# A change to a kernel

A Trainium2 kernel in raw Bass. Each change is traced through the code before it is run; then its result is given, and at the end why.

## The inputs

From the reference program:

~~~python
kernel_name = 'mk_seq_postln_d2_jaxref_r8_9c2f17'
~~~

The reference program's inputs, by name, type and shape:

~~~text
L0_attn_hidden_states: float32 [4, 512, 256]
L0_attn_Wq: float32 [2048, 256]
L0_attn_bq: float32 [2048]
L0_attn_Wk: float32 [512, 256]
L0_attn_bk: float32 [512]
L0_attn_Wv: float32 [512, 256]
L0_attn_bv: float32 [512]
L0_attn_Wo: float32 [256, 2048]
L0_ffn_select_weight: float32 [8, 256, 8]
L0_ffn_select_mean_diff: float32 [8, 256]
L0_ffn_imp_center: float32 [8]
L0_ffn_imp_slope: float32 [8]
L0_ffn_lora_update: float32 [8, 256, 8]
L0_ffn_lora_degen: float32 [8, 256, 8]
L0_ffn_bias_w: float32 [8, 256]
L0_ffn_debias_w: float32 [8, 256]
L1_attn_Wq: float32 [256, 256]
L1_attn_Wk: float32 [256, 256]
L1_attn_Wv: float32 [256, 256]
L1_attn_Wo: float32 [256, 256]
L1_attn_bo: float32 [256]
L1_ffn_G: float32 [256, 8]
L1_ffn_gate_w: float32 [8, 32, 256]
L1_ffn_up_w: float32 [8, 32, 256]
L1_ffn_down_w: float32 [8, 256, 32]
L1_ffn_lora_A: float32 [8, 16, 256]
L1_ffn_lora_B: float32 [8, 256, 16]
~~~

## The kernel

This version passes the check below. Parts that the changes do not touch are left out, as marked.

~~~python
from contextlib import ExitStack
import concourse.bass as bass
from concourse import mybir
F32 = mybir.dt.float32
F32R = mybir.dt.float32r
ALU = mybir.AluOpType
ACT = mybir.ActivationFunctionType
AX = mybir.AxisListType
P = 128
B, T, D = 4, 512, 256
KD = D // P
NT = T // P
# ... lines 13 to 19 left out
U0 = E0 * R0 + E0
Z_MIN = -85.0
H1, DH1 = 16, 16
SCALE1 = DH1 ** -0.5
ROWS_S = 3 * DH1
ROWS_ST = ROWS_S + 2
# ... lines 26 to 31 stand in the diff
WB = E1 * F1
W1 = WA + WB + E1
def tile(x, b, t):
    return x[:, NT * b + t, :] if isinstance(b, int) else x[:, bass.ds(NT * b + t, 1), :].rearrange("p o n -> p (o n)")
# ... lines 36 to 43 left out
def at_least(eng, sem, value):
    if not isinstance(value, int) or value > 0:
        eng.wait_ge(sem, value)
# ... lines 47 to 50 left out
        self.eng, self.sem, self.base, self.n = eng, sem, each * b, 0
# ... lines 52 to 66 left out
def layer0_attention(nc, a, kept):
    with ExitStack() as ctx:
        def sb(name, shape, dt=F32):
            return ctx.enter_context(nc.sbuf_tensor(name, [P] + shape, dt))
        def ps(name):
            return ctx.enter_context(nc.psum_tensor(name, [P, 512], F32))
        def sem(name):
            return ctx.enter_context(nc.semaphore(name))
        xs, stats = kept.xs, kept.stats
        wkv_hi, wkv_lo = kept.wkv[:, 0], kept.wkv[:, 1]
        wq_hi, wq_lo = sb("wq_hi", [KD, H0 * DH0], F32R), sb("wq_lo", [KD, H0 * DH0], F32R)
        wo = sb("wo0", [H0, D])
# ... lines 79 to 189 left out
        def _(pe):
            def key_value(b, t):
                tok = slice(t * P, (t + 1) * P)
# ... lines 193 to 264 left out
            def project(b, n):
# ... lines 266 to 273 left out
                for t in range(NT):
                    tok = slice(t * P, (t + 1) * P)
# ... lines 276 to 385 left out
        def _(dve):
# ... lines 387 to 431 left out
            def invert_tokens(b, half_, i):
                dve.wait_ge(den_ready, 2 * b + half_ + 1)
                tok = slice(i * T // 2, (i + 1) * T // 2)
# ... lines 435 to 512 left out
def update_attention_experts(nc, a, kept, out):
    with ExitStack() as ctx:
        def sb(name, shape, dt=F32, parts=P):
            return ctx.enter_context(nc.sbuf_tensor(name, [parts] + shape, dt))
        def sem(name):
            return ctx.enter_context(nc.semaphore(name))
        xs, stats = kept.xs, kept.stats
        ident, ones, fw, md, slope, center, rank = kept.consts.values()
# ... lines 521 to 523 left out
        wo, bo = sb("wo1", [2, D]), sb("bo", [D])
        win_hi, win_lo = sb("win_hi", [KD, W1], F32R), sb("win_lo", [KD, W1], F32R)
        down1 = sb("down1", [3, D])
# ... lines 527 to 535 left out
        hm = sb("hm", [NT, U0])
        hmT = sb("hmT", [T], parts=U0)
# ... lines 538 to 546 left out
        ctT, rsum, cx = sb("ctT", [T]), sb("rsum", [NT, 4]), sb("cx", [NT, D])
        xk = sb("xk", [2, NT, D])
        x3T_hi, x3T_lo = sb("x3T_hi", [KD, T], F32R), sb("x3T_lo", [KD, T], F32R)
        th, sg, uw = sb("th", [2, E1 * F1]), sb("sg", [E1 * F1]), sb("uw", [E1 * F1])
        hid = sb("hid", [NT, 3 * P])
        turned = sb("turned", [3, T])
        hidT = turned
# ... lines 554 to 560 left out
                  "rstd": sb(f"ln{i}_rstd", [NT])} for i in (2, 3, 4)}
        side = [ctx.enter_context(nc.psum_tensor(f"side{i}", [P, 512], F32)) for i in range(2)]
        side_k = [x[:, :].rearrange("p (k n) -> p k n", k=KD) for x in side]
        side_t = side_k
        bank_s = [ctx.enter_context(nc.psum_tensor(f"bank_s{i}", [P, 512], F32)) for i in range(2)]
        bank_st = [ctx.enter_context(nc.psum_tensor(f"bank_st{i}", [P, 512], F32)) for i in range(2)]
# ... lines 567 to 569 left out
        tile_banks = tuple(bank[:, 0:D] for bank in bank_s + bank_st)
# ... lines 571 to 576 left out
        half_ready, zeros_ready, v_ones_ready, k_ones_in = sem("half_ready"), sem("zeros_ready"), sem("v_ones_ready"), sem("k_ones_in")
        fprod_ready, fsum_done, fconst_ready = sem("fprod_ready"), sem("fsum_done"), sem("fconst_ready")
        rstd1_ready, x1_ready = sem("rstd1_ready"), sem("x1_ready")
# ... lines 580 to 582 left out
        hmT_done, hmT_ready, up_done, r2_ready = sem("hmT_done"), sem("hmT_ready"), sem("up_done"), sem("r2_ready")
        bn_ready, merge_step, var_ready, rstd_ready, shift_ready, x_ready = (
            {i: sem(f"ln{i}_{n}_ready") for i in (2, 3, 4)} for n in ("bn", "merge", "var", "rstd", "shift", "x"))
# ... lines 586 to 593 left out
        ct_ready, ctT_done, rsum_ready, cx_ready = sem("ct_ready"), sem("ctT_done"), sem("rsum_ready"), sem("cx_ready")
        wo_done, r3_ready = sem("wo_done"), sem("r3_ready")
        x3T_done, x3T_hi_ready, x3T_lo_ready = sem("x3T_done"), sem("x3T_hi_ready"), sem("x3T_lo_ready")
        up_in_done, gate_in_done = sem("up_in_done"), sem("gate_in_done")
        th_ready, uw_ready, sg_ready, hid_ready = sem("th_ready"), sem("uw_ready"), sem("sg_ready"), sem("hid_ready")
        lgT_done, lgT_ready, lg_done = sem("lgT_done"), sem("lgT_ready"), sem("lg_done")
        route_step, rel_ready, re_ready, w_ready = sem("route_step"), sem("rel_ready"), sem("re_ready"), sem("w_ready")
# ... lines 601 to 606 stand in the diff
        def _(sp):
            def load_stack(b, i):
                half_, keys = divmod(i, 2)
                stack = ks if keys else qs
                base = ROW_TILE * half_
                hi_rows, lo_row = ((0, DH1), 2 * DH1) if keys else ((0, 2 * DH1), DH1)
                def rows_out(src, row):
                    sp.dma_start(stack[base + row:base + row + DH1, b % 2, :, :].bitcast(F32),
                                 src[:, i % 2, :].bitcast(F32)).then_inc(stack_in[half_], 16)
                at_least(sp, st_done, 64 * (b - 1))
                sp.wait_ge(qk_hi_ready, 4 * b + i + 1)
                for row in hi_rows:
                    rows_out(qk_hi, row)
                sp.wait_ge(qk_lo_ready, 4 * b + i + 1)
                rows_out(qk_lo, lo_row)
            def shift(b, g):
                sp.wait_ge(sh_ready, 4 * b + g + 1)
                heads = slice(4 * (g % 2), 4 * (g % 2) + 4)
                for i in range(2):
                    row = ROW_TILE * (g // 2) + ROWS_S + i
                    sp.dma_start(qs[row:row + 1, b % 2, heads, :].bitcast(F32), sh[4 * i:4 * i + 4, :].bitcast(F32)).then_inc(shift_in, 16)
            def store(b):
                sp.wait_ge(x_ready[4], NT * (b + 1))
                sp.dma_start(out.rearrange("b (c p h) d -> b p c (h d)", p=P, h=2)[b],
                             xk[:, b % 2, :, :].rearrange("p (c h) d -> p c (h d)", h=2)).then_inc(stored, 16)
            def body(b):
                shift(b, 1)
                if b + 1 < B:
                    load_stack(b + 1, 0)
# ... lines 636 to 643 left out
                if b + 1 < B:
                    shift(b + 1, 0)
            for dst, name in CONSTS:
                sp.dma_start(whole(dst), a[name]).then_inc(consts_in, 16)
            sp.dma_start(down1[:, :, :], a["down1"]).then_inc(stored, 16)
            sp.wait_ge(ones_row_ready, 1)
            for half_ in range(2):
                row = ROW_TILE * half_ + ROWS_S
                sp.dma_start(ks[row:row + 2, :, :, :].rearrange("p a h (c m) -> p (a h c) m", m=P).bitcast(F32),
                             ones_row[:, :].rearrange("p (o m) -> p o m", o=1).broadcast_to([2, H1 * NT, P]).bitcast(F32)).then_inc(k_ones_in, 16)
# ... lines 654 to 658 left out
            store(B - 2)
            for c in range(2):
                sp.wait_ge(x_ready[4], NT * (B - 1) + 2 * (c + 1))
                sp.dma_start(out[B - 1, c * 2 * P:(c + 1) * 2 * P].rearrange("(p h) d -> p (h d)", h=2),
                             xk[:, (B - 1) % 2, 2 * c:2 * c + 2, :].rearrange("p h d -> p (h d)")).then_inc(stored, 16)
            sp.wait_ge(stored, 16 * (B + 2))
        @block.gpsimd
        def _(pool):
            def rstd(i, b):
                pool.wait_ge(var_ready[i], b + 1)
                pool.tensor_tensor(ln[i]["rstd"][:, :], ln[i]["var"][:, :], half[:, 0:NT], ALU.pow).then_inc(rstd_ready[i], 1)
                pool.wait_ge(rstd_ready[i], b + 1)
                pool.tensor_tensor(ln[i]["shift"][:, :], ln[i]["mean_neg"][:, :], ln[i]["rstd"][:, :], ALU.mult).then_inc(shift_ready[i], 1)
            def hidden_update(b):
                pool.wait_ge(gate_ready, b + 1)
                for t in range(NT):
                    pool.tensor_tensor(hm[:, t, 0:E0 * R0].rearrange("p (n r) -> p n r", r=R0),
                                       pr[:, t, E0 * S0:E0 * (S0 + R0)].rearrange("p (n r) -> p n r", r=R0),
                                       over_last(hm[:, t, E0 * R0:U0], R0), ALU.mult).then_inc(hm_ready, 1)
            def keep_x2(b):
                pool.wait_ge(x2T_done, 2 * (b + 1))
                pool.tensor_tensor(tiles(xs, b), xf[:, :, :], over_tiles(bo[:, :]), ALU.add).then_inc(x2_kept, 1)
            def body(b):
                if b + 1 < B:
                    rstd(2, b + 1)
                if b > 0:
                    rstd(3, b - 1)
                if b + 1 < B:
                    keep_x2(b + 1)
                if b > 1:
# ... lines 689 to 712 stand in the diff
        def _(pe):
            last_read = {}
            def take(bank):
                if bank in last_read:
                    pe.wait_ge(*last_read[bank])
            def turn(src, done, ready, b, i):
                pe.wait_ge(ready, NT * b + 2 * i + 2)
# ... lines 720 to 723 left out
                mm.then_inc(done, 1)
# ... lines 725 to 727 left out
            def select(b, i):
                pe.wait_ge(x1T_ready, 2 * b + i + 1)
                take(i)
                for t in range(2):
                    tok = (2 * i + t) * P
                    for k in range(KD):
                        mm = pe.matmul(side_t[i][:, t, 0:W0], x1T[:, k, tok:tok + P], fw[:, k, :], start=k == 0, stop=k == KD - 1)
                mm.then_inc(pr_done, 1)
# ... lines 736 to 746 stand in the diff
                for t in range(2):
                    tok = (2 * i + t) * P
                    mm = pe.matmul(side_t[i][:, t, :], hmT[:, tok:tok + P], down0[:, :], start=True, stop=True)
# ... lines 750 to 754 left out
            def query_key(b, i):
                pe.wait_ge(x2T_lo_ready, 2 * (b + 1))
                take(i % 2)
                first = (i % 2) * D + (i // 2) * P
# ... lines 759 to 766 left out
            def value(b, i):
                pe.wait_ge(x2T_lo_ready, 2 * (b + 1))
                take(i)
                for t in range(2):
                    tok = slice((2 * i + t) * P, (2 * i + t + 1) * P)
# ... lines 772 to 778 left out
            def heads_of(h, rows_):
                first = ROW_TILE * (h // (H1 // 2))
                return slice(first, first + rows_), h % (H1 // 2)
            def score(b, h, t):
                if h % 8 == 0 and t == 0:
                    pe.wait_ge(stack_in[h // 8], 16 * STACK_DMAS * (b + 1))
                u = 4 * h + t
                at_least(pe, max_ready, 64 * b + u - 1)
                part, slot = heads_of(h, ROWS_S)
                pe.matmul(bank_s[u % 2][:, :], qs[part, b % 2, slot, t * P:(t + 1) * P], ks[part, b % 2, slot, :],
                          start=True, stop=True).then_inc(s_done, 1)
            def turn_max(b, g):
                pe.wait_ge(nmax_lo_ready, 4 * b + g + 1)
                take("t")
                for t in range(NT):
                    mm = pe.transpose(bank_t[0:8, t * P:(t + 1) * P], nmax_parts[:, t, :].bitcast(F32), ident[:, :])
                mm.then_inc(maxT_done, 1)
                last_read["t"] = (sh_ready, 4 * b + g + 1)
            def turned_score(b, s, j):
# ... lines 798 to 802 left out
                part, slot = heads_of(h, ROWS_ST)
                pe.matmul(bank_st[u % 2][:, :], ks[part, b % 2, slot, kt * P:(kt + 1) * P], qs[part, b % 2, slot, :],
                          start=True, stop=True).then_inc(st_done, 1)
            def context(b, s):
                g, kt = divmod(s, 4)
                if s == 0:
                    pe.wait_ge(v_ready, 2 * (b + 1))
                    pe.wait_ge(v_ones_ready, 1)
# ... lines 811 to 817 left out
            def turn_context(b, g):
                pe.wait_ge(ct_ready, 4 * b + g + 1)
                take("t")
                for t in range(NT):
# ... lines 822 to 838 stand in the diff
            def route(b):
                pe.wait_ge(x3T_lo_ready, 2 * (b + 1))
                take("t")
# ... lines 842 to 853 left out
            def expert_part(b, t, cols, bank, done):
                tok = slice(t * P, (t + 1) * P)
# ... lines 856 to 860 left out
                mm.then_inc(done, 1)
            def expert_up(b, t):
                take(0)
                expert_part(b, t, slice(WA, WA + WB), side[0], up_in_done)
                last_read[0] = (uw_ready, NT * b + t + 1)
            def expert_gate(b, t):
                take(1)
                expert_part(b, t, slice(0, WA), side[1], gate_in_done)
# ... lines 869 to 904 stand in the diff
                        update(b + 1, n)
                    if n in (2, 3) and back2:
                        expert_out(b - 2, n - 2)
                    if n in (4, 5) and back:
                        out_project(b - 1, n - 4)
                    if n in (6, 7) and more:
                        turn_x2(b + 1, n - 6)
                    if n in (8, 9) and more:
                        query_key(b + 1, n - 8)
# ... lines 914 to 937 stand in the diff
                    if n in (11, 19):
# ... lines 939 to 945 stand in the diff
            pe.wait_ge(kept.consts_in, 16 * len(kept.consts))
# ... lines 947 to 956 left out
            turn_hm(0)
            for i in range(2):
                update(0, i)
            for i in range(2):
# ... lines 961 to 967 stand in the diff
            for i in range(2):
# ... lines 969 to 991 stand in the diff
            expert_gate(B - 1, 0)
            expert_up(B - 1, 0)
            turn_logits(B - 1)
            for t in range(1, NT):
                if t == NT - 1:
                    pe.wait_ge(rel_ready, B)
                expert_part(B - 1, t, slice(WA, WA + WB), last_banks[t][1], up_in_done)
# ... lines 999 to 1006 stand in the diff
                act.wait_ge(shift_ready[i], b + 1)
                for t in ts:
                    act.activation(x[:, t, :], x[:, t, :], ACT.Identity, bias=ln[i]["shift"][:, t:t + 1],
                                   scale=ln[i]["rstd"][:, t:t + 1]).then_inc(x_ready[i], 1)
            def x1T_out(b, i):
                act.wait_ge(x1T_done, 2 * b + i + 1)
                act.activation(x1T[:, :, half_tokens(i)], side_k[i], ACT.Copy).then_inc(x1T_ready, 1)
            def squares(b, ts):
                act.wait_ge(x1_ready, NT * (b + 1))
                at_least(act, hm_ready, NT * b)
                for t in ts:
                    act.activation(squared[:, t, :], xf[:, t, :], ACT.Square, accum_out=ssq[:, t:t + 1]).then_inc(ssq_ready, 1)
            def gate_exp(b):
                act.wait_ge(zc_ready, b + 1)
# ... lines 1021 to 1027 stand in the diff
            def qk_out(b, i):
                act.wait_ge(qk_done, 4 * b + i + 1)
                at_least(act, stack_in[1 - i // 2], 16 * STACK_DMAS * (b + i // 2))
                act.activation(qk_hi[:, i % 2, :], side[i % 2][:, :], ACT.Copy).then_inc(qk_hi_ready, 1)
            def value_out(b, i):
                act.wait_ge(v_ones_ready, 1)
                at_least(act, pv_done, SUBS * (b - 1))
                act.wait_ge(vp_done, 2 * b + i + 1)
                act.activation(v[:, b % 2, half_tiles(i), :, 0:DH1], side[i][:, :].rearrange("p (t h d) -> p t h d", t=2, d=DH1),
                               ACT.Copy).then_inc(v_ready, 1)
# ... lines 1038 to 1048 left out
            def context_out(b, g):
                act.wait_ge(pv_done, SUBS * b + 4 * g + 4)
                at_least(act, ctT_done, 4 * b + g)
                act.activation(ctT[:, :], bank_c[:, :], ACT.Copy).then_inc(ct_ready, 1)
            def x3T_out(b, i):
                act.wait_ge(x3T_done, 2 * b + i + 1)
                act.activation(x3T_hi[:, :, half_tokens(i)], side_k[i], ACT.Copy).then_inc(x3T_hi_ready, 1)
            def tanh(b, t, bank=side[1]):
                act.wait_ge(gate_in_done, NT * b + t + 1)
                at_least(act, sg_ready, NT * b + t - 1)
                act.activation(th[:, t % 2, :], bank[:, 0:E1 * F1], ACT.Tanh, scale=0.5).then_inc(th_ready, 1)
            def lgT_out(b):
                act.wait_ge(lgT_done, b + 1)
                act.activation(lgT, bank_t[0:E1, :], ACT.Copy).then_inc(lgT_ready, 1)
            def route_exp(b):
                act.wait_ge(rel_ready, b + 1)
# ... lines 1065 to 1078 stand in the diff
                    if n in (6, 7) and more:
                        x2T_out(b + 1, n - 6)
                    if n in (8, 9) and more:
                        qk_out(b + 1, n - 8)
                    if n in (8, 16, 24):
                        context_out(b, n // 8 - 1)
                    if n == 9 and back:
                        normalize(3, b - 1, xk[:, (b - 1) % 2])
                    if n in (10, 11) and back:
                        x3T_out(b - 1, n - 10)
# ... lines 1089 to 1117 stand in the diff
                x1T_out(0, i)
            squares(0, range(NT))
            for i, n0, n1, hi in ((0, 0, KD * 3 * D, wqkv_hi), (1, KD * 3 * D, KD * (3 * D + W1), win_hi)):
                act.wait_ge(raw_in[i], 16)
                act.activation(hi[:, :, :].rearrange("p k n -> p (k n)"), raw[:, n0:n1], ACT.Copy).then_inc(w_hi_ready, 1)
            gate_exp(0)
            hmT_out(0)
# ... lines 1125 to 1131 stand in the diff
            for i in range(2):
# ... lines 1133 to 1145 stand in the diff
            lgT_out(B - 1)
            route_exp(B - 1)
            for t in range(NT):
                tanh(B - 1, t, last_banks[t][0])
# ... lines 1150 to 1153 left out
        def _(dve):
            def normalize_x1(b, ts=range(NT)):
                at_least(dve, x2_kept, b)
                for t in ts:
                    dve.tensor_scalar(xf[:, t, :], tile(xs, b, t), tile(stats, b, t)[:, 0:1],
                                      rstd1[:, NT * b + t:NT * b + t + 1], ALU.add, ALU.mult).then_inc(x1_ready, 1)
# ... lines 1160 to 1166 left out
            def projections(b, i):
                dve.wait_ge(pr_done, 2 * b + i + 1)
                dve.tensor_tensor(pr[:, half_tiles(i), :], side_t[i][:, :, 0:W0],
                                  fconst[:, :].rearrange("p (o n) -> p o n", o=1).broadcast_to([P, 2, W0]), ALU.subtract).then_inc(pr_ready, 1)
# ... lines 1171 to 1174 left out
                dve.tensor_reduce(gt["score"][:, :, :], pr2[:, :, :].rearrange("p t (n s) -> p t n s", s=S0), AX.X, ALU.add)
# ... lines 1176 to 1183 left out
            def gate_pick(b):
# ... lines 1185 to 1192 left out
            def tile_stats(i, x, ts):
                for t in ts:
                    dve.bn_stats(ln[i]["bn"][:, t, :], x[:, t, :]).then_inc(bn_ready[i], 1)
            def merge(i, b):
                dve.wait_ge(bn_ready[i], NT * (b + 1))
                merge_stats(dve, Steps(dve, merge_step[i], MERGE_STEPS, b), ln[i]["bn"], ln[i]["tmp"],
                            by_tile(ln[i]["mean_neg"]), by_tile(ln[i]["var"])).then_inc(var_ready[i], 1)
# ... lines 1200 to 1206 left out
            def expert_stats(b, i):
                dve.wait_ge(r4_ready, 2 * b + i + 1)
                tile_stats(4, xk[:, b % 2], (2 * i, 2 * i + 1))
# ... lines 1210 to 1214 left out
            def x2T_rest(b, i):
                dve.wait_ge(x2T_hi_ready, 2 * b + i + 1)
                dve.tensor_tensor(x2T_lo[:, :, half_tokens(i)], side_k[i], x2T_hi[:, :, half_tokens(i)].bitcast(F32),
                                  ALU.subtract).then_inc(x2T_lo_ready, 1)
            def qk_rest(b, i):
                dve.wait_ge(qk_hi_ready, 4 * b + i + 1)
                dve.tensor_tensor(qk_lo[:, i % 2, :], side[i % 2][:, :], qk_hi[:, i % 2, :].bitcast(F32), ALU.subtract).then_inc(qk_lo_ready, 1)
            def maxima(b, h, ts):
                g, j = divmod(h, 4)
                for t in ts:
                    u = 4 * h + t
                    dve.wait_ge(s_done, 64 * b + u + 1)
                    dve.tensor_reduce(nmax[:, g, t, j:j + 1], bank_s[u % 2][:, :], AX.X, ALU.max, negate=True).then_inc(max_ready, 1)
            def split_maxima(b, g):
                dve.wait_ge(max_ready, 64 * b + 16 * (g + 1))
                at_least(dve, maxT_done, 4 * b + g)
                dve.tensor_copy(nmax_parts[:, :, 0:4], nmax[:, g, :, :]).then_inc(nmax_hi_ready, 1)
                dve.wait_ge(nmax_hi_ready, 4 * b + g + 1)
                dve.tensor_tensor(nmax_parts[:, :, 4:8], nmax[:, g, :, :], nmax_parts[:, :, 0:4].bitcast(F32), ALU.subtract).then_inc(nmax_lo_ready, 1)
            def context_out(b, g):
# ... lines 1235 to 1240 left out
                for t in range(NT):
                    cp = dve.tensor_tensor(cx[:, t, 4 * g * DH1:4 * (g + 1) * DH1].rearrange("p (j d) -> p j d", d=DH1),
                                           tj[:, t, :, 0:DH1], over_last(rsum[:, t, :], DH1), ALU.mult)
                cp.then_inc(cx_ready, 1)
            def add_attention(b, i):
                dve.wait_ge(wo_done, 2 * b + i + 1)
                dve.wait_ge(x2_kept, b + 1)
                dve.wait_ge(stored, 16 * max(b, 1))
                dve.tensor_tensor(xk[:, b % 2, half_tiles(i), :], side_t[i], tiles(xs, b)[:, half_tiles(i), :], ALU.add).then_inc(r3_ready, 1)
            def x3T_rest(b, i):
                dve.wait_ge(x3T_hi_ready, 2 * b + i + 1)
                dve.tensor_tensor(x3T_lo[:, :, half_tokens(i)], side_k[i], x3T_hi[:, :, half_tokens(i)].bitcast(F32),
                                  ALU.subtract).then_inc(x3T_lo_ready, 1)
            def by_expert(x):
                return x.rearrange("p (e f) -> p e f", e=E1)
            def weighted_up(b, t, bank=side[0]):
                if t == 0:
                    dve.wait_ge(w_ready, 2 * (b + 1))
                else:
                    dve.wait_ge(hid_ready, NT * b + t)
                dve.wait_ge(up_in_done, NT * b + t + 1)
                dve.tensor_tensor(by_expert(uw[:, :]), by_expert(bank[:, 0:WB]), over_last(rt["wh"][:, t, :], F1), ALU.mult).then_inc(uw_ready, 1)
            def hidden(b, t, bank=side[1]):
# ... lines 1264 to 1294 left out
                                         op0=ALU.mult, op1=ALU.mult).then_inc(w_ready, 1)
            def add_experts(b, i):
# ... lines 1297 to 1312 stand in the diff
                    if n in (1, 2) and more:
                        add_update(b + 1, n - 1)
                    if n in (3, 4) and back2:
                        add_experts(b - 2, n - 3)
                    if n in (3, 4) and more:
                        update_stats(b + 1, (0, 1) if n == 3 else (2, 3))
                    if n == 4 and more:
                        merge(2, b + 1)
                    if n in (5, 6) and back:
# ... lines 1322 to 1329 stand in the diff
                        qk_rest(b + 1, n - 9)
                    if n == 9:
                        split_maxima(b, 2)
                    if n in (10, 18, 26):
                        context_out(b, n // 8 - 1)
                    if n in (11, 12) and back:
# ... lines 1336 to 1367 stand in the diff
            for k in range(KD):
# ... lines 1369 to 1374 left out
                                     op0=ALU.mult, op1=ALU.mult).then_inc(fprod_ready, 1)
# ... lines 1376 to 1382 stand in the diff
            gate_pick(0)
# ... lines 1384 to 1389 left out
            update_stats(0, range(NT))
# ... lines 1391 to 1424 stand in the diff
            route_first(B - 1)
            route_second(B - 1)
            for t in range(NT):
# ... lines 1428 to 1438 stand in the diff
    def __init__(self, nc, ctx):
        def sb(name, shape):
            return ctx.enter_context(nc.sbuf_tensor(name, [P] + shape, F32))
        self.xs, self.stats = sb("xs", [B * NT, D]), sb("stats", [B * NT, 2])
# ... lines 1443 to 1509 left out
~~~

## The check

Each version is built for the chip and then run in the instruction-level simulator with its race detector on. The run must end, and the outputs must be finite and agree with the reference within bounds. A version can fail by a data race, a semaphore race, a deadlock, NaN or inf, wrong values, a read of memory that it has not written, or a refusal by the build. The simulator fills memory that was never written with NaN and refuses most reads of bytes that still belong to an earlier tile.

## Change 1, to the kernel above

~~~diff
--- before.py
+++ after.py
@@ -26,6 +26,8 @@
 ROW_TILE = 64
 SUBS = 16
 LEAD = 8
+FIRST_LEAD = 4
+FIRST_HALVES = 2 * (LEAD - FIRST_LEAD)
 SLOTS = 8
 E1, F1, R1 = 8, 32, 16
 WA = E1 * F1 + E1 * R1
@@ -601,6 +603,16 @@
         hidT_done, hidT_ready, down_done, r4_ready, stored = (
             sem("hidT_done"), sem("hidT_ready"), sem("down_done"), sem("r4_ready"), sem("stored"))
         STACK_DMAS = 6
+        def scores_beside(b, n, j):
+            if b == 0 and n < FIRST_HALVES:
+                first = 4 * FIRST_LEAD + 4 * n + 2 * (j % 2)
+                return [(0, first), (0, first + 1)]
+            u = 4 * (n // 2 + LEAD) + j
+            if u < 64:
+                return [(b, u)]
+            return [(b + 1, u - 64)] if b + 1 < B else []
+        def expert_half(b):
+            return 20 if b + 1 < B else 16
         CONSTS = [(down0, "down0"), (bo, "bo"), (wo, "wo1")]
         block = ctx.enter_context(nc.Block())
         @block.sync
@@ -689,24 +701,25 @@
                     rstd(4, b - 2)
                 if b + 2 < B:
                     hidden_update(b + 2)
+                if b + 1 == B:
+                    rstd(4, b - 1)
             pool.memset(half[:, :], -0.5).then_inc(half_ready, 1)
             pool.wait_ge(half_ready, 1)
-            for i, part in enumerate((slice(0, NT), slice(NT, B * NT))):
+            def rstd_x1(part):
                 pool.tensor_tensor(rstd1[:, part].rearrange("p (t o) -> p t o", o=1), stats[:, part, 1:2],
                                    half[:, part].rearrange("p (t o) -> p t o", o=1), ALU.pow).then_inc(rstd1_ready, 1)
-                pool.wait_ge(rstd1_ready, i + 1)
+            rstd_x1(slice(0, NT))
+            hidden_update(0)
             pool.memset(v[:, :, :, :, :], 0.0).then_inc(zeros_ready, 1)
             pool.wait_ge(zeros_ready, 1)
             pool.memset(v[:, :, :, :, DH1:DH1 + 1], 1.0).then_inc(v_ones_ready, 1)
-            pool.wait_ge(v_ones_ready, 1)
-            hidden_update(0)
+            rstd_x1(slice(NT, B * NT))
             pool.wait_ge(consts_in, 16 * len(CONSTS))
             rstd(2, 0)
             keep_x2(0)
             hidden_update(1)
             for b in range(B):
                 body(b)
-            rstd(4, B - 2)
             rstd(3, B - 1)
             rstd(4, B - 1)
         @block.tensor
@@ -736,11 +749,11 @@
                 last_read[i] = (pr_ready, 2 * b + i + 1)
             def turn_hm(b):
                 pe.wait_ge(hm_ready, NT * (b + 1))
-                take(1)
+                take(0)
                 for t in range(NT):
-                    mm = pe.transpose(side[1][0:U0, t * P:(t + 1) * P], hm[:, t, :], ident[:, :])
+                    mm = pe.transpose(side[0][0:U0, t * P:(t + 1) * P], hm[:, t, :], ident[:, :])
                 mm.then_inc(hmT_done, 1)
-                last_read[1] = (hmT_ready, b + 1)
+                last_read[0] = (hmT_ready, b + 1)
             def update(b, i):
                 pe.wait_ge(hmT_ready, b + 1)
                 take(i)
@@ -822,17 +835,21 @@
                     mm = pe.transpose(bank_t[:, t * P:(t + 1) * P], ctT[:, t * P:(t + 1) * P], ident[:, :])
                 mm.then_inc(ctT_done, 1)
                 last_read["t"] = (cx_ready, 4 * b + g + 1)
-            def out_project(b, c, to=None):
+            def out_project(b, c):
                 pe.wait_ge(cx_ready, 4 * (b + 1))
-                if to is None:
-                    take(c)
+                take(c)
                 for half_ in range(2):
                     for i in range(2):
-                        mm = pe.matmul(to[2 * c + half_] if to else side_t[c][:, half_, :], cx[:, 2 * half_ + i, c * P:(c + 1) * P], wo[:, i, :],
-                                       start=i == 0, stop=i == 1)
+                        mm = pe.matmul(side_t[c][:, half_, :], cx[:, 2 * half_ + i, c * P:(c + 1) * P], wo[:, i, :], start=i == 0, stop=i == 1)
                 mm.then_inc(wo_done, 1)
-                if to is None:
-                    last_read[c] = (r3_ready, 2 * b + c + 1)
+                last_read[c] = (r3_ready, 2 * b + c + 1)
+            def out_project_last(b):
+                pe.wait_ge(cx_ready, 4 * (b + 1))
+                for t in range(NT):
+                    c, half_ = divmod(t, 2)
+                    for i in range(2):
+                        mm = pe.matmul(tile_banks[t], cx[:, 2 * half_ + i, c * P:(c + 1) * P], wo[:, i, :], start=i == 0, stop=i == 1)
+                    mm.then_inc(wo_done, 1)
             def turn_x3(b, i):
                 turn(xk[:, b % 2], x3T_done, x_ready[3], b, i)
                 last_read[i] = (x3T_lo_ready, 2 * b + i + 1)
@@ -869,36 +886,38 @@
                 last_read[1] = (sg_ready, NT * b + t + 1)
             def turn_hidden(b, c):
                 pe.wait_ge(hid_ready, NT * (b + 1))
-                take(c % 2)
+                take((c + 1) % 2)
                 for t in range(NT):
-                    mm = pe.transpose(side[c % 2][:, t * P:(t + 1) * P], hid[:, t, c * P:(c + 1) * P], ident[:, :])
+                    mm = pe.transpose(side[(c + 1) % 2][:, t * P:(t + 1) * P], hid[:, t, c * P:(c + 1) * P], ident[:, :])
                 mm.then_inc(hidT_done, 1)
-                last_read[c % 2] = (hidT_ready, 3 * b + c + 1)
-            def expert_out(b, i, to=None):
+                last_read[(c + 1) % 2] = (hidT_ready, 3 * b + c + 1)
+            def expert_out(b, i):
                 pe.wait_ge(hidT_ready, 3 * (b + 1))
-                if to is None:
-                    take(i)
+                take(i)
                 for t in range(2):
                     tok = (2 * i + t) * P
                     for c in range(3):
-                        mm = pe.matmul(to[2 * i + t] if to else side_t[i][:, t, :], hidT[:, c, tok:tok + P], down1[:, c, :], start=c == 0, stop=c == 2)
+                        mm = pe.matmul(side_t[i][:, t, :], hidT[:, c, tok:tok + P], down1[:, c, :], start=c == 0, stop=c == 2)
                 mm.then_inc(down_done, 1)
-                if to is None:
-                    last_read[i] = (r4_ready, 2 * b + i + 1)
-            def pair(b, s, js):
-                for j in js:
-                    turned_score(b, s, j)
-                    if s + LEAD < H1:
-                        score(b, s + LEAD, j)
-                    elif b + 1 < B:
-                        score(b + 1, s + LEAD - H1, j)
+                last_read[i] = (r4_ready, 2 * b + i + 1)
+            def expert_out_last(b):
+                pe.wait_ge(hidT_ready, 3 * (b + 1))
+                for t in range(NT):
+                    for c in range(3):
+                        mm = pe.matmul(tile_banks[t], hidT[:, c, t * P:(t + 1) * P], down1[:, c, :], start=c == 0, stop=c == 2)
+                    mm.then_inc(down_done, 1)
+            def pair(b, n):
+                for j in ((2, 3) if n % 2 else (0, 1)):
+                    turned_score(b, n // 2, j)
+                    for batch, u in scores_beside(b, n, j):
+                        score(batch, u // 4, u % 4)
             def body(b):
                 more, most, back, back2 = b + 1 < B, b + 2 < B, b > 0, b > 1
+                e = expert_half(b)
                 for n in range(2 * SUBS):
-                    s = n // 2
-                    pair(b, s, (2, 3) if n % 2 else (0, 1))
-                    if n % 2 == 0 and s:
-                        context(b, s - 1)
+                    pair(b, n)
+                    if n % 2 == 0 and n:
+                        context(b, n // 2 - 1)
                     elif n == 0 and back:
                         context(b - 1, SUBS - 1)
                     if n < 2 and more:
@@ -914,24 +933,26 @@
                     if n in (10, 11) and back:
                         turn_x3(b - 1, n - 10)
                     if n in (12, 13) and more:
-                        query_key(b + 1, n - 10)
+                        value(b + 1, n - 12)
                     if n in (14, 15) and more:
-                        value(b + 1, n - 14)
+                        query_key(b + 1, n - 12)
                     if n in (16, 17) and most:
                         turn_x1(b + 2, n - 16)
-                    if n in (18, 22, 24, 26) and back:
-                        expert_up(b - 1, max(0, n // 2 - 10))
-                    if n in (19, 23, 25, 27) and back:
-                        expert_gate(b - 1, max(0, n // 2 - 10))
-                    if n in (20, 21) and most:
-                        select(b + 2, n - 20)
-                    if n in (28, 29, 30) and back:
-                        turn_hidden(b - 1, n - 28)
-                    if n == 31 and most:
+                    if n in (18, 19) and most:
+                        select(b + 2, n - 18)
+                    if n in (e, e + 2, e + 4, e + 6) and back:
+                        expert_up(b - 1, (n - e) // 2)
+                    if n in (e + 1, e + 3, e + 5, e + 7) and back:
+                        expert_gate(b - 1, (n - e) // 2)
+                    if n == 28 and most:
                         turn_hm(b + 2)
+                    if n in (e + 9, e + 10, e + 11) and back:
+                        turn_hidden(b - 1, n - e - 9)
+                    if n in (28, 29) and not more:
+                        expert_out(b - 1, n - 28)
                     if n == 1 and back:
                         turn_context(b - 1, 3)
-                    if n == 3:
+                    if n == 4:
                         turn_max(b, 1)
                     if n in (9, 17, 25):
                         turn_context(b, n // 8 - 1)
@@ -939,7 +960,7 @@
                         turn_max(b, n // 8 + 1)
                     if n == 13 and back:
                         route(b - 1)
-                    if n == 14 and back:
+                    if n == (15 if more else 14) and back:
                         turn_logits(b - 1)
                     if n == 27 and more:
                         turn_max(b + 1, 0)
@@ -961,7 +982,7 @@
                 turn_x2(0, i)
             pe.wait_ge(w_hi_ready, 2)
             pe.wait_ge(w_lo_ready, 2)
-            for i in range(4):
+            for i in range(2):
                 query_key(0, i)
             for i in range(2):
                 value(0, i)
@@ -969,23 +990,20 @@
                 turn_x1(1, i)
             for i in range(2):
                 select(1, i)
-            for h in range(LEAD):
+            for h in range(FIRST_LEAD):
                 for t in range(NT):
                     score(0, h, t)
-                if h == 3:
-                    turn_hm(1)
-                if h == 5:
-                    turn_max(0, 0)
+                if h < 2:
+                    query_key(0, 2 + h)
+            turn_hm(1)
+            turn_max(0, 0)
             pe.wait_ge(k_ones_in, 32)
             for b in range(B):
                 body(b)
             context(B - 1, SUBS - 1)
-            for i in range(2):
-                expert_out(B - 2, i)
             turn_context(B - 1, 3)
             pe.wait_ge(ct_ready, 4 * B)
-            for c in range(2):
-                out_project(B - 1, c, tile_banks)
+            out_project_last(B - 1)
             for i in range(2):
                 turn_x3(B - 1, i)
             route(B - 1)
@@ -999,8 +1017,7 @@
                 expert_part(B - 1, t, slice(0, WA), last_banks[t][0], gate_in_done)
             for c in range(3):
                 turn_hidden(B - 1, c)
-            for i in range(2):
-                expert_out(B - 1, i, tile_banks)
+            expert_out_last(B - 1)
         @block.scalar
         def _(act):
             def normalize(i, b, x, ts=range(NT)):
@@ -1021,7 +1038,7 @@
                 act.activation(gt["e"][:, :, :], gt["zc"][:, :, :], ACT.Exp, scale=-1.0).then_inc(ge_ready, 1)
             def hmT_out(b):
                 act.wait_ge(hmT_done, b + 1)
-                act.activation(hmT[:, :], side[1][0:U0, :], ACT.Copy).then_inc(hmT_ready, 1)
+                act.activation(hmT[:, :], side[0][0:U0, :], ACT.Copy).then_inc(hmT_ready, 1)
             def x2T_out(b, i):
                 act.wait_ge(x2T_done, 2 * b + i + 1)
                 act.activation(x2T_hi[:, :, half_tokens(i)], side_k[i], ACT.Copy).then_inc(x2T_hi_ready, 1)
@@ -1065,14 +1082,15 @@
                 act.activation(rt["e"][:, :, :], rt["rel"][:, :, :], ACT.Exp).then_inc(re_ready, 1)
             def hidden_out(b, c):
                 act.wait_ge(hidT_done, 3 * b + c + 1)
-                act.activation(hidT[:, c, :], side[c % 2][:, :], ACT.Copy).then_inc(hidT_ready, 1)
+                act.activation(hidT[:, c, :], side[(c + 1) % 2][:, :], ACT.Copy).then_inc(hidT_ready, 1)
             def body(b):
                 more, most, back, back2 = b + 1 < B, b + 2 < B, b > 0, b > 1
+                e = expert_half(b)
                 for n in range(2 * SUBS):
                     exponentials(b, n // 2, (2, 3) if n % 2 else (0, 1))
                     if n == 0 and back:
                         context_out(b - 1, 3)
-                    if n == 3:
+                    if n == 4:
                         shift_out(b, 1)
                     if n == 5 and more:
                         normalize(2, b + 1, xf)
@@ -1089,29 +1107,31 @@
                     if n in (11, 19):
                         shift_out(b, n // 8 + 1)
                     if n in (12, 13) and more:
-                        qk_out(b + 1, n - 10)
+                        value_out(b + 1, n - 12)
                     if n == 13 and back:
                         lgT_out(b - 1)
                     if n in (14, 15) and more:
-                        value_out(b + 1, n - 14)
+                        qk_out(b + 1, n - 12)
                     if n in (16, 17) and most:
                         x1T_out(b + 2, n - 16)
-                    if n == 16 and back:
+                    if n == (17 if more else 15) and back:
                         route_exp(b - 1)
                     if n in (17, 18) and most:
                         squares(b + 2, (0, 1) if n == 17 else (2, 3))
                     if n in (20, 21) and back2:
                         normalize(4, b - 2, xk[:, b % 2], (0, 1) if n == 20 else (2, 3))
-                    if n in (19, 23, 25, 27) and back:
-                        tanh(b - 1, max(0, n // 2 - 10))
-                    if n == 23 and most:
+                    if n in (e + 1, e + 3, e + 5, e + 7) and back:
+                        tanh(b - 1, (n - e) // 2)
+                    if n == 22 and most:
                         gate_exp(b + 2)
                     if n == 27 and more:
                         shift_out(b + 1, 0)
-                    if n in (28, 29, 30) and back:
-                        hidden_out(b - 1, n - 28)
-                    if n == 31 and most:
+                    if n == 28 and most:
                         hmT_out(b + 2)
+                    if n in (e + 9, e + 10, e + 11) and back:
+                        hidden_out(b - 1, n - e - 9)
+                    if n == 31 and not more:
+                        normalize(4, b - 1, xk[:, (b - 1) % 2])
             act.wait_ge(kept.consts_in, 16 * len(kept.consts))
             act.activation(ones_row[:, :], ones[0:2, :], ACT.Copy).then_inc(ones_row_ready, 1)
             for i in range(2):
@@ -1125,7 +1145,7 @@
             normalize(2, 0, xf)
             for i in range(2):
                 x2T_out(0, i)
-            for i in range(4):
+            for i in range(2):
                 qk_out(0, i)
             for i in range(2):
                 value_out(0, i)
@@ -1133,13 +1153,14 @@
                 x1T_out(1, i)
             squares(1, range(NT))
             gate_exp(1)
+            for i in (2, 3):
+                qk_out(0, i)
             hmT_out(1)
             shift_out(0, 0)
             act.wait_ge(w_lo_ready, 2)
             for b in range(B):
                 body(b)
             context_out(B - 1, 3)
-            normalize(4, B - 2, xk[:, B % 2])
             normalize(3, B - 1, xk[:, (B - 1) % 2])
             for i in range(2):
                 x3T_out(B - 1, i)
@@ -1297,16 +1318,16 @@
                 dve.wait_ge(down_done, 2 * b + i + 1)
                 ts = half_tiles(i)
                 dve.tensor_tensor(xk[:, b % 2, ts, :], side_t[i], xk[:, b % 2, ts, :], ALU.add).then_inc(r4_ready, 1)
-            def pair(b, s, ts):
-                if s + LEAD < H1:
-                    maxima(b, s + LEAD, ts)
-                elif b + 1 < B:
-                    maxima(b + 1, s + LEAD - H1, ts)
+            def pair(b, n):
+                for j in ((2, 3) if n % 2 else (0, 1)):
+                    for batch, u in scores_beside(b, n, j):
+                        maxima(batch, u // 4, (u % 4,))
             def body(b):
                 more, most, back, back2 = b + 1 < B, b + 2 < B, b > 0, b > 1
+                e = expert_half(b)
                 for n in range(2 * SUBS):
-                    pair(b, n // 2, (2, 3) if n % 2 else (0, 1))
-                    if n == 0:
+                    pair(b, n)
+                    if n == (0 if b else 3):
                         split_maxima(b, 1)
                     if n == 2 and back:
                         context_out(b - 1, 3)
@@ -1322,8 +1343,9 @@
                         add_attention(b - 1, n - 5)
                     if n in (6, 7) and back:
                         attention_stats(b - 1, n - 6)
-                    if n in (7, 8) and more:
-                        x2T_rest(b + 1, n - 7)
+                    if n == 7 and more:
+                        x2T_rest(b + 1, 0)
+                        x2T_rest(b + 1, 1)
                     if n == 8 and back:
                         merge(3, b - 1)
                     if n in (9, 10) and more:
@@ -1336,32 +1358,38 @@
                         x3T_rest(b - 1, n - 11)
                     if n in (11, 12) and back2:
                         expert_stats(b - 2, n - 11)
-                    if n in (13, 14) and more:
-                        qk_rest(b + 1, n - 11)
                     if n in (13, 14) and most:
                         normalize_x1(b + 2, (0, 1) if n == 13 else (2, 3))
-                    if n == 15 and back:
+                    if n == 14 and back2:
+                        merge(4, b - 2)
+                    if n in (15, 16) and more:
+                        qk_rest(b + 1, n - 13)
+                    if n == (16 if more else 15) and back:
                         route_rel(b - 1)
-                    if n == 15 and back2:
-                        merge(4, b - 2)
                     if n == 16:
                         split_maxima(b, 3)
-                    if n == 17 and back:
+                    if n == (18 if more else 16) and back:
                         route_first(b - 1)
-                    if n == 18 and back:
+                    if n == (19 if more else 17) and back:
                         route_second(b - 1)
-                    if n in (19, 23, 25, 27) and back:
-                        weighted_up(b - 1, max(0, n // 2 - 10))
-                    if n in (20, 24, 26, 28) and back:
-                        hidden(b - 1, max(0, n // 2 - 11))
-                    if n in (21, 22) and most:
-                        projections(b + 2, n - 21)
-                    if n == 22 and most:
+                    if n in (19, 20) and most:
+                        projections(b + 2, n - 19)
+                    if n == 20 and most:
                         gate_scores(b + 2)
+                    if n in (e + 1, e + 3, e + 5, e + 7) and back:
+                        weighted_up(b - 1, (n - e) // 2)
+                    if n in (e + 2, e + 4, e + 6, e + 8) and back:
+                        hidden(b - 1, (n - e) // 2 - 1)
+                    if n == 23 and most:
+                        gate_pick(b + 2)
                     if n == 25 and more:
                         split_maxima(b + 1, 0)
-                    if n == 27 and most:
-                        gate_pick(b + 2)
+                    if n in (29, 30) and not more:
+                        add_experts(b - 1, n - 29)
+                    if n == 31 and not more:
+                        expert_stats(b - 1, 0)
+                        expert_stats(b - 1, 1)
+                        merge(4, b - 1)
             dve.wait_ge(kept.consts_in, 16 * len(kept.consts))
             dve.wait_ge(rstd1_ready, 1)
             normalize_x1(0)
@@ -1376,7 +1404,6 @@
             dve.wait_ge(fsum_done, 1)
             dve.tensor_copy(fconst[:, :], bank_t[:, 0:W0]).then_inc(fconst_ready, 1)
             dve.wait_ge(fconst_ready, 1)
-            dve.wait_ge(rstd1_ready, 2)
             for i in range(2):
                 projections(0, i)
             gate_scores(0)
@@ -1391,34 +1418,38 @@
             merge(2, 0)
             for i in range(2):
                 x2T_rest(0, i)
-            for i in range(4):
+            for i in range(2):
                 qk_rest(0, i)
+            dve.wait_ge(rstd1_ready, 2)
             normalize_x1(1)
             for i in range(2):
                 projections(1, i)
             gate_scores(1)
+            maxima(0, 0, range(NT))
+            qk_rest(0, 2)
             gate_pick(1)
-            for h in range(LEAD):
+            maxima(0, 1, range(NT))
+            qk_rest(0, 3)
+            for h in range(2, FIRST_LEAD):
                 maxima(0, h, range(NT))
-                if h == 3:
-                    split_maxima(0, 0)
+            split_maxima(0, 0)
             for b in range(B):
                 body(b)
-            for i in range(2):
-                add_experts(B - 2, i)
             context_out(B - 1, 3)
             last = xk[:, (B - 1) % 2]
+            def add_tile(t, done, base, other, ready):
+                dve.wait_ge(done, base + t + 1)
+                dve.tensor_tensor(last[:, t, :], tile_banks[t], other, ALU.add).then_inc(ready, 1)
+            def tile_stats_last(i, t, ready, base):
+                dve.wait_ge(ready, base + t + 1)
+                tile_stats(i, last, (t,))
             dve.wait_ge(stored, 16 * (B - 1))
             for t in range(NT):
-                dve.wait_ge(wo_done, 2 * (B - 1) + t // 2 + 1)
-                dve.tensor_tensor(last[:, t, :], tile_banks[t], tile(xs, B - 1, t), ALU.add).then_inc(r3_ready, 1)
-            for t in range(NT):
-                dve.wait_ge(r3_ready, 2 * (B - 1) + t + 1)
-                tile_stats(3, last, (t,))
+                add_tile(t, wo_done, 2 * (B - 1), tile(xs, B - 1, t), r3_ready)
+                if t:
+                    tile_stats_last(3, t - 1, r3_ready, 2 * (B - 1))
+            tile_stats_last(3, NT - 1, r3_ready, 2 * (B - 1))
             merge(3, B - 1)
-            for i in range(2):
-                expert_stats(B - 2, i)
-            merge(4, B - 2)
             for i in range(2):
                 x3T_rest(B - 1, i)
             route_rel(B - 1)
@@ -1428,11 +1459,10 @@
                 weighted_up(B - 1, t, last_banks[t][1])
                 hidden(B - 1, t, last_banks[t][0])
             for t in range(NT):
-                dve.wait_ge(down_done, 2 * (B - 1) + t // 2 + 1)
-                dve.tensor_tensor(last[:, t, :], tile_banks[t], last[:, t, :], ALU.add).then_inc(r4_ready, 1)
-            for t in range(NT):
-                dve.wait_ge(r4_ready, 2 * (B - 1) + t + 1)
-                tile_stats(4, last, (t,))
+                add_tile(t, down_done, 2 * (B - 1), last[:, t, :], r4_ready)
+                if t:
+                    tile_stats_last(4, t - 1, r4_ready, 2 * (B - 1))
+            tile_stats_last(4, NT - 1, r4_ready, 2 * (B - 1))
             merge(4, B - 1)
 class Kept:
     CONSTS = (("ident", [P]), ("ones_pp", [P]), ("fw", [KD, W0]), ("md", [KD, 2 * E0]), ("slope", [E0]), ("center", [E0]), ("rank", [E0]))
~~~

### Trace

1. Hunks in order.
   - Constants: FIRST_LEAD 4, FIRST_HALVES 8; `scores_beside` and `expert_half` (20, or 16 in the last batch).
   - Pool: `rstd(4, b - 1)` inside the last body; `hidden_update(0)` and `rstd_x1` reordered; two waits dropped.
   - PE: `turn_hm` moves to side[0]; `turn_hidden` uses side (c+1)%2; `out_project_last` and `expert_out_last` increment wo_done and down_done per tile; body slots shift; the prologue issues scores for 4 heads.
   - ACT: the same bank swaps and slots; `normalize(4, b - 1, ...)` at n == 31 of the last body.
   - DVE: `pair` uses `scores_beside`; `add_experts`, `expert_stats` and `merge(4, ...)` of batch 2 move into the last body, ahead of the wait on `stored`; the tails go through `add_tile` and `tile_stats_last`.

2. Does the score sequence have a hole? At b=0, n=0 j=0 gives u=16,17 and j=1 gives 18,19. n=1 (j=2,3) gives 20 to 23; n=7 ends at 47. n=8 gives 4*(4+8)=48, n=15 ends at 63, and n=16 starts batch 1 at u=0. At b=3, n=16 gives the empty list. PE and DVE call the same function, so `max_ready >= 64b+u-1` sees matching order on bank_s[u%2].

3. Maxima groups at b=0: `split_maxima(0,1)` at n=3 needs max_ready 32, and u=31 is reduced in pair(3). PE `turn_max(0,1)` and ACT `shift_out` sit at n=4. Group 2 at n=9 needs 48, reached at n=7. Group 3 at n=16 needs 64, reached at n=15. For b>0, u=31 is reduced at n=31 of the preceding body. No cycle here.

4. Prologue deadlock? PE runs scores of head 0, `query_key(0,2)`, head 1, `query_key(0,3)`, heads 2 and 3, `turn_hm(1)`, `turn_max`. DVE runs maxima 0, `qk_rest(0,2)`, `gate_pick(1)`, maxima 1, `qk_rest(0,3)`, maxima 2 and 3, split. ACT `qk_out(0,2)` follows `gate_exp(1)`, which needs zc from `gate_scores(1)`, issued before maxima 0. Pool `hidden_update(1)` needs gate_ready 2 from `gate_pick(1)`, ahead of `turn_hm(1)`. `turn_hm` takes bank 0, last read by `qk_rest(0,2)`. All of these resolve.

5. Pool's dropped waits: `normalize_x1(0)` reads the first rstd1 part after `rstd1_ready >= 1`. The second part is read in `normalize_x1(1)`, after `dve.wait_ge(rstd1_ready, 2)`. `value_out` waits on v_ones_ready itself. `hidden_update(0)` waits on gate_ready, and the printed gate steps do not need part two. Closed on the printed lines.

6. Side banks in a middle body (b=1, e=20). Value uses n=12,13 and query n=14,15, drained by DVE at 15,16. turn_x1 is 16,17; select 18,19, drained by projections at 19,20. expert_up is 20,22,24,26, drained at 21,23,25,27. Gate is 21 to 27 odd, with tanh in the same slots and hidden at 22 to 28. `turn_hm` at n=28 takes bank 0 after uw_ready; gate_pick at 23 feeds it. turn_hidden at 29,30,31 uses banks 1,0,1, and bank 0 waits for hmT_ready from ACT at n=28. The next `update` takes 0 and 1 after hidT_ready. The reader expressions in `turn_hm`, `hmT_out`, `turn_hidden` and `hidden_out` agree on banks.

7. Last body (b=3, e=16). turn_logits 14; route_rel and route_exp 15; route_first 16; route_second 17, before `weighted_up` in the same n. Hidden ends at 24, turn_hidden runs 25 to 27, expert_out 28,29, add_experts 29,30. At n=31 come stats and `merge(4, 2)`. Pool reaches `rstd(4,2)` after rstd(3,2) and rstd(4,1), and ACT normalizes at n=31. Are ln[4] buffers still being read? `normalize(4,1)` at n=20,21 precedes ACT's hidden_out, which precedes down_done and thus the merge. The chain closes that.

8. Tail banks: `out_project_last` waits cx_ready 16, and `pe.wait_ge(ct_ready, 4 * B)` stands before it, so the bank_s and bank_st readers are past. Each tile is a separate bank, so DVE reads bank t while PE writes t+1. Counts: wo_done base 6 gives 7 to 10; add_tile waits 6+t+1. down_done and r4_ready have the same base, since batch 2 leaves 6. `expert_out_last` waits hidT_ready 12, after the hidden reads.

9. Who can satisfy `dve.wait_ge(stored, 16 * (B - 1))`, value 48? It protects xk slot 1, which store(1) reads, before `add_tile` overwrites it. The intended contributors are down1, store(0) and store(1). Is store(2) held back until this wait passes? `store(b)` is gated by `sp.wait_ge(x_ready[4], NT * (b + 1))`, here 12.
   - Before: DVE issued `merge(4, B - 2)` after the wait for 48. Pool's rstd, ACT's normalize and SP's store(2) all hung off that merge, so store(2) could not increment until 48 had been seen.
   - After: `merge(4, b - 1)` is at n=31 of body(3), before `context_out(B - 1, 3)` and the wait. ACT's normalize is also at n=31, and its x_ready[4] reaches 12 with nothing depending on the DVE wait. ACT's context_out(3,3), which feeds DVE's context_out, even comes later in ACT's stream.

10. Does anything else order store(1) against store(2)? Both increment `stored` from the SP queue. The printed `store` waits only on x_ready[4], then starts the DMA. The Trainium skill's DMA page says completion is not FIFO per issuing engine, and that two DMAs in flight sharing one semaphore can pass a wait before the earlier has landed. So 48 can be met by 32 plus part of store(1) plus part of store(2), while store(1) still reads xk slot 1. Lines 636 to 643 and 654 to 658 are left out; a wait on `stored` there would close it, and none is printed.

11. Do the earlier waits share this? `add_attention(2)` waits 32 at n=5 of body(3), while store(1) needs normalize(4,1) at n=20,21, downstream of DVE's n=14 merge. `add_attention(1)` waits 16 in body(2), before store(0)'s merge. Both keep later increments behind the wait. Only the tail lost this. SP's final wait, 16*6=96, is the full total.

12. Weighing: schedules, banks and counts hold where printed. The one fault is the wait for 48 on `stored`, now unordered with store(2)'s increment. In simulated time store(1) probably finishes long before, so values and the data itself likely stay right; what a detector would meet is the semaphore ambiguity. The forecast is a semaphore race at the tail, with some doubt for the unseen SP lines.

Verdict before the run: it fails with a semaphore race (chance of passing: 29 in 100).

### Result

The version failed with a semaphore race.

~~~text
SemaphoreRace: DVE (I-7789) waits for semaphore $244 stored >= 48, which can be met by SP (I-2796) (incremented it to 48) and also by SP (I-2798) (incremented it to 64): on hardware the wait may pass after either.
~~~

## Trying a fix

Steps 9 and 10 found this: in the message, 48 is the target of `dve.wait_ge(stored, 16 * (B - 1))`, I-2796 is store(1) reaching 48 and I-2798 is store(2) reaching 64. The repair tried here starts store(2) after the three counted increments.

~~~diff
--- before.py
+++ after.py
@@ -669,4 +669,5 @@
             for b in range(B):
                 body(b)
+            sp.wait_ge(stored, 16 * (B - 1))
             store(B - 2)
             for c in range(2):
~~~

The SP queue now starts store(2) only after down1, store(0) and store(1) have raised `stored` to 48, so its increment is ordered after everything that the DVE wait counts. Those three DMAs are issued earlier in the SP stream, store(1) likely in a left-out line, so no cycle forms. Counts and memory stay unchanged. The remaining risk is a second fault hidden behind this first message; the printed schedule shows none. Chance of passing: 86 in 100.

The patched version passed the check.

The run confirms that no race is reported once `sp.wait_ge(stored, 16 * (B - 1))` precedes `store(B - 2)`; the patched version was not run on a chip. This cures the fault: store(2) starts after the increments that DVE counts. It gives up any overlap of store(1) with store(2). The repair did not have to take this form: starting store(2) after DVE's wait, as before the change, would also have been safe. That store(0) and store(1) come earlier in SP's stream rests on left-out lines. Step 11's earlier waits need no mending.

## Why change 1 failed

The rule is that, on a semaphore shared by several DMAs, an increment which a wait still to be met did not count is safe only when it is ordered after that wait, or after the increments that the wait counted. Before the change the first order held: `merge(4, B - 2)` came after DVE's wait, and `store(2)` hung on that merge.

The Trainium skill's DMA page gives the mechanism: two DMAs in flight on one semaphore can jointly meet a wait before the earlier one has landed. A chip could therefore overwrite xk while `store(1)` still reads it (not run).

The trace in hindsight. The forecast of a semaphore race at the tail was right. Steps 9 and 10 decided it and hold. Step 10 rested on left-out SP lines, and the message settles that no effective wait stood there. Step 11 holds too: the patched version passed with the earlier waits on `stored` unchanged. Step 5 rested partly on left-out gate lines. Step 12's guess that the data likely stay right in simulated time is not settled, since the report concerns the semaphore only.

To carry over. When work that gates a later DMA is moved ahead of a wait on a semaphore shared by several DMAs, list every increment. Check that each one beyond the awaited count is still ordered after the wait, or after the increments that the wait counts.
